# A change to a kernel

A Trainium2 kernel in raw Bass. Each change is traced through the code before it is run; then its result is given, and at the end why.

## The inputs

From the reference program:

~~~python
kernel_name = 'mk_lm_tower_d2_tok_ids512_r4_ac5a49'
~~~

The reference program's inputs, by name, type and shape:

~~~text
x: int32 [64, 128]
L0_tok_emb: float32 [8000, 128]
L0_tok_pos: float32 [1, 1024, 128]
L0_tok_ln1_s: float32 [2, 128]
L0_tok_ln1_b: float32 [2, 128]
L0_tok_Wqk: float32 [2, 128, 128]
L0_tok_Wv: float32 [2, 128, 128]
L0_tok_Wo: float32 [2, 128, 128]
L0_tok_rots: float32 [2, 8, 4, 16, 32]
L0_tok_ln2_s: float32 [2, 128]
L0_tok_ln2_b: float32 [2, 128]
L0_tok_W1: float32 [2, 128, 512]
L0_tok_b1: float32 [2, 512]
L0_tok_W2: float32 [2, 512, 128]
L0_tok_b2: float32 [2, 128]
L0_attn_f_in_proj: float32 [512, 128]
L0_attn_f_conv_w: float32 [256, 1, 2]
L0_attn_f_conv_b: float32 [256]
L0_attn_f_x_proj: float32 [40, 256]
L0_attn_f_dt_w: float32 [256, 8]
L0_attn_f_dt_b: float32 [256]
L0_attn_f_A_log: float32 [256, 16]
L0_attn_f_Dskip: float32 [256]
L0_attn_f_out_proj: float32 [128, 256]
L0_attn_b_in_proj: float32 [512, 128]
L0_attn_b_conv_w: float32 [256, 1, 2]
L0_attn_b_conv_b: float32 [256]
L0_attn_b_x_proj: float32 [40, 256]
L0_attn_b_dt_w: float32 [256, 8]
L0_attn_b_dt_b: float32 [256]
L0_attn_b_A_log: float32 [256, 16]
L0_attn_b_Dskip: float32 [256]
L0_attn_b_out_proj: float32 [128, 256]
L0_attn_ffn_w1: float32 [512, 128]
L0_attn_ffn_b1: float32 [512]
L0_attn_ffn_w2: float32 [128, 512]
L0_attn_ffn_b2: float32 [128]
L0_attn_ln1_g: float32 [128]
L0_attn_ln1_b: float32 [128]
L0_attn_ln2_g: float32 [128]
L0_attn_ln2_b: float32 [128]
L0_ffn_router_w: float32 [128, 8]
L0_ffn_router_b: float32 [8]
L0_ffn_w1: float32 [8, 128, 512]
L0_ffn_b1: float32 [8, 512]
L0_ffn_w2: float32 [8, 512, 128]
L0_ffn_b2: float32 [8, 128]
L1_attn_W_Q: float32 [8, 64, 128]
L1_attn_W_K: float32 [8, 64, 128]
L1_attn_W_V: float32 [8, 64, 128]
L1_attn_W_O: float32 [128, 512]
L1_ffn_and_w1: float32 [160, 160]
L1_ffn_and_b1: float32 [160]
L1_ffn_and_w2: float32 [160, 160]
L1_ffn_and_b2: float32 [160]
L1_ffn_or_w1: float32 [160, 160]
L1_ffn_or_b1: float32 [160]
L1_ffn_or_w2: float32 [160, 160]
L1_ffn_or_b2: float32 [160]
L1_ffn_xor_w1: float32 [160, 160]
L1_ffn_xor_b1: float32 [160]
L1_ffn_xor_w2: float32 [160, 160]
L1_ffn_xor_b2: float32 [160]
~~~

## The kernel

This version passes the check below. Parts that the changes do not touch are left out, as marked.

~~~python
from contextlib import ExitStack
import numpy as np
import concourse.bass as bass
from concourse import mybir
F32 = mybir.dt.float32
BF16 = mybir.dt.bfloat16
I32 = mybir.dt.int32
ALU = mybir.AluOpType
ACT = mybir.ActivationFunctionType
AX_X = mybir.AxisListType.X
NSEQ, L, D = 64, 128, 128
SEQS = 4
T = SEQS * L
NG = NSEQ // SEQS
V = 8000
TH, TDH = 8, 16
DI, DS, DTR = 256, 16, 8
HALVES = DI // 128
NE = 8
FF = 512
NF = FF // 128
AH, ADH = 8, 64
NIB = ((16, 0, 0), (48, 1, 0), (32, 0, 1), (64, 1, 1))
GE, RESULT = 160, 64
OUT_LO, OUT_HI = 80, 96
TINY = 1e-18
ROUND = 12582912.0
END = 1 << 20
BODY_MAIN = 209
TOK0 = 400
TAIL_STEPS = list(range(100, 157)) + list(range(200, 248)) + list(range(300, 325))
TOKEN_STEPS = list(range(TOK0, TOK0 + 72))
DIR, SCAN = 90, 13
WEIGHT = [1.0 for k in range(BODY_MAIN)]
SHARE = [sum(WEIGHT[:k + 1]) / sum(WEIGHT) for k in range(BODY_MAIN)]
BLOB = (
    [("ident", 128), ("mean", 128), ("headsum", 128), ("pos", L),
     ("wqk0", 128), ("wqk1", 128), ("wv0", 128), ("wv1", 128), ("wo0", 128), ("wo1", 128)]
    + [(f"tw1_{l}", FF) for l in range(2)] + [(f"tw2_{l}", FF) for l in range(2)]
    + [(f"{d}in", 2 * DI) for d in "fb"] + [(f"{d}xbc", HALVES * 96) for d in "fb"]
    + [(f"{d}xdt", HALVES * DTR) for d in "fb"] + [(f"{d}dtw", DI) for d in "fb"]
    + [(f"{d}out", HALVES * 128) for d in "fb"] + [(f"{d}alog", HALVES * DS) for d in "fb"]
    + [("mw1", FF), ("mw2", FF)]
    + [("router", NE), ("routerb", NE), ("before", NE * NE), ("ew1", NE * FF), ("ew2", NE * FF)]
    + [("aq", AH * ADH), ("ak", AH * ADH), ("av", AH * ADH), ("ao", 4 * 128), ("keep", 128), ("push", 128)]
    + [("nibval", 64), ("opsel", 64), ("lw1", 3 * 128 + 96), ("lw2", 6 * 128), ("lw2t", 6 * 128)]
)
COLS = (
    ["eps", "one", "tiny", "small", "mask16", "neg16", "c0"]
    + [f"t{n}{l}" for n in ("l1s", "l1b", "l2s", "l2b", "b2") for l in range(2)]
    + [f"tb1_{l}{c}" for l in range(2) for c in range(NF)]
    + [f"{d}{n}{h}" for d in "fb" for n in ("w0", "w1", "cb", "dtb", "dsk") for h in range(HALVES)]
    + [f"mb1_{c}" for c in range(NF)] + ["mb2", "mg1", "mn1", "mg2", "mn2"]
    + [f"eb1_{e}{c}" for e in range(NE) for c in range(NF)] + [f"eb2_{e}" for e in range(NE)]
    + [f"lb1_{o}" for o in range(4)] + [f"lb2_{o}" for o in range(3)] + ["digit"]
)
AT, n = {}, 0
for name, width in BLOB:
    AT[name] = (n, width)
    n += width
NBLOB = n
COL = {name: i for i, name in enumerate(COLS)}
BITS = [("bcast", 2 * DS * 128), ("fieldcum", 128), ("opcode", 128), ("anyop", 128), ("mark", 128)]
BAT, n = {}, 0
for name, width in BITS:
    BAT[name] = (n, width)
    n += width
NBITS = n
def build(nc, ids_d, emb_d, blob_d, cols_d, bits_d, out_d, groups=NG):
    ctx = ExitStack()
    def sb(name, shape, dt=F32):
        return ctx.enter_context(nc.sbuf_tensor(name, shape, dt))
    W = sb("weights", [128, NBLOB])
    COLT = sb("columns", [128, len(COLS)])
    SEL = sb("selections", [128, NBITS], BF16)
    NEGA = sb("neg_a", [128, 2 * HALVES * DS])
    def w(name, rows=128, a=0, n=None, p0=0):
        at, width = AT[name]
        return W[p0:p0 + rows, at + a:at + a + (width if n is None else n)]
    def col(name, rows=128):
        return COLT[0:rows, COL[name]:COL[name] + 1]
    def sel(name, rows=128, a=0, n=128):
        return SEL[0:rows, BAT[name][0] + a:BAT[name][0] + a + n]
    h_next, h_cur = sb("h_next", [128, T]), sb("h_cur", [128, T])
    h1, h1c = sb("h1", [128, T]), sb("h1c", [128, T])
    m_xin, m_xr, m_x1 = sb("m_xin", [128, T]), sb("m_xr", [128, T]), sb("m_x1", [128, T])
    m_xc, m_sq, m_rs = sb("m_xc", [128, T]), sb("m_sq", [128, T]), sb("m_rs", [128, T])
    m_u = sb("m_u", [128, HALVES, T])
    m_g = sb("m_gate", [128, HALVES, T])
    m_dt = sb("m_dt", [128, HALVES, T])
    m_dtu = sb("m_dtu", [128, HALVES, T])
    m_s = [sb(f"m_s{i}", [128, HALVES, T]) for i in range(3)]
    m_e, m_l, m_d = m_s
    hs = m_s[0]
    dbu = [m_s[1], m_s[2]]
    da = sb("decay", [128, 2, HALVES, T])
    hc = sb("h_times_c", [128, 2, HALVES, T])
    bs = sb("b_rows", [128, 2, T])
    bc3 = sb("bc_parts", [96, T], BF16)
    mid = hc[0:96, 0, 0].bitcast(BF16)[:, 0:T]
    dtr = hc[0:DTR, 0, 1]
    side = sb("side", [128, 25, T])
    s_xc, s_sq, s_rs, s_xn = (side[:, i] for i in range(4))
    idx = sb("id_tile", [128, SEQS], I32)
    idxf = sb("ids_f", [128, 2, SEQS])
    idx2 = sb("row_tile", [128, SEQS], I32)
    small = sb("small", [128, 64])
    bank = [ctx.enter_context(nc.psum_tensor(f"bank{i}", [128, T], F32)) for i in range(8)]
    A, B, C = bank[5], bank[6], bank[7]
    class Semaphores(dict):
        def __missing__(self, name):
            self[name] = ctx.enter_context(nc.semaphore(name))
            return self[name]
    s = Semaphores()
    count = {}
    def tick(ins, name):
        count[name] = count.get(name, 0) + 1
        ins.then_inc(s[name], 1)
        return count[name]
    def link(eng, ins, name):
        eng.wait_ge(s[name], tick(ins, name))
    set_up = ExitStack()
    done = {x: set_up.enter_context(nc.semaphore("set_" + x)) for x in ("cols", "bits", "stage", "w", "a", "v0", "v0s", "c0", "nega", "c0s")}
    with nc.Block() as block:
        @block.sync
        def _(sp):
            sp.dma_start(COLT[:, :], cols_d).then_inc(done["cols"], 16)
            stage = m_s[0][:, :, :].rearrange("p a t -> p (a t)")
            for i in range(0, NBITS, 1024):
                k = min(1024, NBITS - i)
                if i:
                    sp.wait_ge(done["bits"], i // 1024)
                sp.dma_start(stage[:, 0:k], bits_d[:, i:i + k]).then_inc(done["stage"], 16)
            sp.dma_start(W[:, :], blob_d).then_inc(done["w"], 16)
        @block.scalar
        def _(act):
            stage = m_s[0][:, :, :].rearrange("p a t -> p (a t)")
            for i in range(0, NBITS, 1024):
                k = min(1024, NBITS - i)
                act.wait_ge(done["stage"], 16 * (i // 1024 + 1))
                nc.scalar.activation(SEL[:, i:i + k], stage[:, 0:k], ACT.Copy).then_inc(done["bits"], 1)
            act.wait_ge(done["w"], 16)
            n = 2 * HALVES * DS
            nc.scalar.activation(NEGA[:, :], W[:, AT["falog"][0]:AT["falog"][0] + n], ACT.Exp).then_inc(done["a"], 1)
        @block.tensor
        def _(pe):
            pe.wait_ge(done["w"], 16)
            pe.wait_ge(done["cols"], 16)
            nc.tensor.matmul(A[:, 0:1], w("wv0"), col("tl1b0"), start=True, stop=True).then_inc(done["v0"], 1)
            pe.wait_ge(done["v0s"], 1)
            nc.tensor.matmul(A[:, 1:2], w("wo0"), small[:, 0:1], start=True, stop=True).then_inc(done["c0"], 1)
        @block.vector
        def _(dve):
            dve.wait_ge(done["a"], 1)
            nc.vector.tensor_scalar(NEGA[:, :], NEGA[:, :], -1.0, None, ALU.mult).then_inc(done["nega"], 1)
            dve.wait_ge(done["v0"], 1)
            nc.vector.tensor_copy(small[:, 0:1], A[:, 0:1]).then_inc(done["v0s"], 1)
            dve.wait_ge(done["c0"], 1)
            nc.vector.tensor_copy(col("c0"), A[:, 1:2]).then_inc(done["c0s"], 1)
    numbers = sorted(x.num for x in done.values())
    nc.vector.sem_clear(range(numbers[0], numbers[-1] + 1))
    nc.all_engine_barrier()
    set_up.close()
    def body(g_token, do_main, do_tail, g_out, do_token):
        count.clear()
        class Steps:
            def __init__(self, parts):
                self.gen = (t for part in parts for t in part)
                self.at = next(self.gen, END)
            def upto(self, t):
                while self.at <= t:
                    self.at = next(self.gen, END)
        def drive(main, token, tail):
            side_steps = (TAIL_STEPS if do_tail else []) + (TOKEN_STEPS if do_token else [])
            q = Steps(([tail()] if do_tail else []) + ([token()] if do_token else []))
            if do_main:
                m = Steps([main()])
                for k in range(BODY_MAIN):
                    m.upto(k)
                    q.upto(side_steps[int(len(side_steps) * SHARE[k]) - 1])
                m.upto(END - 1)
            q.upto(END - 1)
        TQ = 3 if do_tail else 0
        block = nc.Block()
        with block:
            @block.tensor
            def _(pe):
                mm = nc.tensor.matmul
                def ln(p, q, t0, x, ready, bk):
                    yield t0
                    pe.wait_ge(s[ready[0]], ready[1])
                    tick(mm(bk[:, :], w("mean"), x, start=True, stop=True), p + "mean")
                    yield t0 + 3
                    pe.wait_ge(s[p + "sq"], q + 1)
                    tick(mm(bk[:, :], w("mean"), s_sq if p != "m_" else m_sq[:, :], start=True, stop=True), p + "var")
                def ffn(p, q, t0, x, w1, w2, gbuf, hb, yb, ready):
                    for c in range(NF + 1):
                        yield t0 + 2 * c
                        if c == 0:
                            pe.wait_ge(s[ready[0]], ready[1])
                        if c < NF:
                            if c >= 2:
                                pe.wait_ge(s[p + "g"], q * NF + c - 1)
                            tick(mm(hb[c % 2][:, :], w(w1, a=128 * c, n=128), x, start=True, stop=True), p + "h")
                        if c:
                            pe.wait_ge(s[p + "g"], q * NF + c)
                            tick(mm(yb[:, :], w(w2, a=128 * (c - 1), n=128), gbuf[:, (c - 1) % 2],
                                    start=(c == 1), stop=(c == NF)), p + "y")
                def token():
                    emb = side[:, 18]
                    y1, y2 = side[:, 4], side[:, 5]
                    gbuf = side[:, 6:8]
                    yield TOK0 + 2
                    if do_tail:
                        pe.wait_ge(s["f_osb"], 1)
                    for j in range(SEQS):
                        pe.wait_ge(s[f"t_emb{j}"], 16)
                        last = nc.tensor.transpose(A[:, j * L:(j + 1) * L], emb[:, j * D:(j + 1) * D], w("ident"))
                    tick(last, "t_embT")
                    yield from ln("l_", TQ + 0, TOK0 + 4, y1, ("t_y1", 1), A)
                    yield from ffn("t_", 0, TOK0 + 10, s_xn, "tw1_0", "tw2_0", gbuf, (A, B), C, ("l_ln", TQ + 1))
                    yield from ln("l_", TQ + 1, TOK0 + 20, y2, ("t_y2", 1), A)
                    yield TOK0 + 26
                    pe.wait_ge(s["l_ln"], TQ + 2)
                    tick(mm(A[:, :], w("wqk0"), s_xn, start=True, stop=True), "t_q")
                    tick(mm(B[:, :], w("wqk1"), s_xn, start=True, stop=True), "t_q")
                    for j in range(SEQS):
                        last = mm(C[:, j * D:(j + 1) * D], s_xn[:, j * L:(j + 1) * L], w("wv1"), start=True, stop=True)
                    tick(last, "t_v")
                    yield TOK0 + 28
                    for c, bk in enumerate((A, B)):
                        pe.wait_ge(s["t_qsq"], c + 1)
                        tick(mm(bk[:, :], w("headsum"), side[:, 8 + c], start=True, stop=True), "t_n2")
                    qa, ka, E = side[:, 14:16], side[:, 16:18], side[:, 8:10]
                    vaug = side[:, 18:20].rearrange("p a t -> p (a t)")[:, 0:SEQS * TH * 17]\
                        .rearrange("p (j h e) -> p j h e", j=SEQS, h=TH)
                    for it in range(TH + 1):
                        yield TOK0 + 32 + 2 * it
                        if it < TH:
                            c, r = it // 4, slice(32 * (it % 4), 32 * (it % 4) + 32)
                            if it == 0:
                                pe.wait_ge(s["t_ka"], 1)
                            else:
                                pe.wait_ge(s["t_e"], it)
                            for j in range(SEQS):
                                last = mm(A[:, j * L:(j + 1) * L], ka[r, c, j * L:(j + 1) * L],
                                          qa[r, c, j * L:(j + 1) * L], start=True, stop=True)
                            tick(last, "t_s")
                        if it:
                            pe.wait_ge(s["t_e"], it)
                            if it == 1:
                                pe.wait_ge(s["t_va"], 1)
                            for j in range(SEQS):
                                o = C[:, 136 * j + 17 * (it - 1):136 * j + 17 * it] if j < 3 else B[:, 17 * (it - 1):17 * it]
                                last = mm(o, E[:, (it - 1) % 2, j * L:(j + 1) * L], vaug[:, j, it - 1, :],
                                          start=True, stop=True)
                            tick(last, "t_o")
                    yield TOK0 + 51
                    pe.wait_ge(s["t_on"], 1)
                    for j in range(SEQS):
                        last = nc.tensor.transpose(A[:, j * L:(j + 1) * L], side[:, 20, j * D:(j + 1) * D], w("ident"))
                    tick(last, "t_oT")
                    yield TOK0 + 54
                    pe.wait_ge(s["t_oTs"], 1)
                    tick(mm(A[:, :], w("wo1"), side[:, 21], start=True, stop=True), "t_att")
                    yield from ln("l_", TQ + 2, TOK0 + 56, y1, ("t_y1", 2), A)
                    yield from ffn("t_", 1, TOK0 + 62, s_xn, "tw1_1", "tw2_1", gbuf, (A, B), C, ("l_ln", TQ + 3))
                def main():
                    yield from ln("m_", 0, 0, h_cur[:, :], ("m_in", 1), bank[0])
                    for d, dn in enumerate("fb"):
                        t0 = 6 + DIR * d
                        yield t0
                        if d == 0:
                            pe.wait_ge(s["m_ln"], 1)
                        else:
                            pe.wait_ge(s["m_yg"], 1)
                            pe.wait_ge(s["m_hc"], DS)
                            pe.wait_ge(s["m_bs"], DS)
                        for e in range(2 * HALVES):
                            tick(mm(bank[e][:, :], w(dn + "in", a=128 * e, n=128), m_xin[:, :], start=True, stop=True),
                                 "m_xz")
                        yield t0 + 3
                        pe.wait_ge(s["m_u"], 2 * (d + 1))
                        for h in range(HALVES):
                            mm(bank[0][0:96, :], w(dn + "xbc", a=96 * h, n=96), m_u[:, h],
                               start=(h == 0), stop=(h == HALVES - 1))
                        for h in range(HALVES):
                            last = mm(bank[1][0:DTR, :], w(dn + "xdt", a=DTR * h, n=DTR), m_u[:, h],
                                      start=(h == 0), stop=(h == HALVES - 1))
                        tick(last, "m_x")
                        yield t0 + 5
                        pe.wait_ge(s["m_dtr"], d + 1)
                        pe.wait_ge(s["m_gate"], 2 * (d + 1))
                        for h in range(HALVES):
                            tick(mm(bank[2 + h][:, :], w(dn + "dtw", rows=DTR, a=128 * h, n=128), dtr,
                                    start=True, stop=True), "m_dtp")
                        for st in range(DS + 4):
                            n = d * DS + st
                            yield t0 + SCAN + 4 * st
                            if st == 0:
                                pe.wait_ge(s["m_bc"], d + 1)
                                pe.wait_ge(s["m_v"], d + 1)
                            if st < DS:
                                if st:
                                    pe.wait_ge(s["m_bs"], n)
                                tick(mm(bank[2][:, :], sel("bcast", 96, a=128 * st), bc3[:, :], start=True, stop=True),
                                     "m_b")
                            for h in range(HALVES):
                                if 3 <= st < DS + 3:
                                    if h == 0:
                                        pe.wait_ge(s["m_hc"], n - 2)
                                    else:
                                        yield t0 + SCAN + 4 * st + 1
                                    last = mm(bank[h][:, :], w("ident"), hc[:, (st - 3) % 2, h], start=(st == 3),
                                              stop=(st == DS + 2))
                            if 3 <= st < DS + 3:
                                tick(last, "m_y")
                            yield t0 + SCAN + 4 * st + 2
                            if 1 <= st <= DS:
                                if st >= 3:
                                    pe.wait_ge(s["m_hc"], n - 2)
                                tick(mm(bank[3 + (st - 1) % 2][:, :], sel("bcast", 96, a=128 * (DS + st - 1)), bc3[:, :],
                                        start=True, stop=True), "m_c")
                        yield t0 + SCAN + 75
                        pe.wait_ge(s["m_yg"], d + 1)
                        for h in range(HALVES):
                            last = mm(bank[4][:, :], w(dn + "out", a=128 * h, n=128), m_g[:, h],
                                      start=(h == 0), stop=(h == HALVES - 1))
                        tick(last, "m_yo")
                    yield from ln("m_", 1, 186, m_xr[:, :], ("m_xr", 2), bank[0])
                    yield from ffn("mf_", 0, 192, m_x1[:, :], "mw1", "mw2", m_u, (bank[0], bank[1]), bank[2], ("m_ln", 2))
                    yield from ln("m_", 2, 202, m_xr[:, :], ("m_xr", 3), bank[0])
                def tail():
                    h2, h3 = side[:, 4], side[:, 5]
                    yield from ln("l_", 0, 100, h1c[:, :], ("e_in", 1), A)
                    yield 106
                    pe.wait_ge(s["l_ln"], 1)
                    for j in range(SEQS):
                        last = mm(A[:, j * NE:(j + 1) * NE], s_xn[:, j * L:(j + 1) * L], w("router"), start=True, stop=True)
                    tick(last, "e_lg")
                    yield 110
                    pe.wait_ge(s["e_comb"], 1)
                    comb = side[:, 11, 0:SEQS * NE]
                    for j in range(SEQS):
                        last = nc.tensor.transpose(B[0:NE, j * L:(j + 1) * L], comb[:, j * NE:(j + 1) * NE], w("ident"))
                    tick(last, "e_cT")
                    gbuf, cT = side[:, 6:8], side[0:NE, 10]
                    for e in range(NE):
                        yield 112 + e
                        if e == 0:
                            pe.wait_ge(s["e_cTs"], 1)
                        if e >= 2:
                            pe.wait_ge(s["e_cd" if e % 2 else "e_ca"], e // 2)
                        tick(mm((A, C)[e % 2][:, :], w("ident", rows=NE, a=e, n=1).to_broadcast([NE, 128]), cT,
                                start=True, stop=True), "e_cb")
                    for n in range(NE * NF + 2):
                        yield 121 + n
                        if n < NE * NF:
                            if n < 2:
                                pe.wait_ge(s["e_cd" if n % 2 else "e_ca"], 4)
                            else:
                                pe.wait_ge(s["e_g"], n - 1)
                            tick(mm((A, C)[n % 2][:, :], w("ew1", a=128 * n, n=128), s_xn, start=True, stop=True), "e_h")
                        if n >= 2:
                            k = n - 2
                            pe.wait_ge(s["e_g"], k + 1)
                            if k % NF == 0 and k:
                                pe.wait_ge(s["e_t"], k // NF)
                            tick(mm(B[:, :], w("ew2", a=128 * k, n=128), gbuf[:, k % 2],
                                    start=(k % NF == 0), stop=(k % NF == NF - 1)), "e_y")
                    yield from ln("l_", 1, 200, h2, ("e_out", 1), A)
                    q, k, v = side[:, 6:10], side[:, 10:14], side[:, 14:18]
                    for i in range(8):
                        yield 206 + i
                        if i == 0:
                            pe.wait_ge(s["l_ln"], 2)
                        if i >= 2:
                            pe.wait_ge(s["a_ke" if i % 2 else "a_qe"], i // 2)
                        tick(mm((A, B)[i % 2][:, :], w("ak" if i % 2 else "aq", a=128 * (i // 2), n=128), s_xn,
                                start=True, stop=True), "a_qk")
                        if i % 2 == 0:
                            if i:
                                pe.wait_ge(s["a_ve"], i // 2)
                            tick(mm(C[:, :], s_xn[:, i // 2 * L:(i // 2 + 1) * L], w("av"), start=True, stop=True), "a_v")
                    E, ET, zT = (side[:, 19], side[:, 1]), side[:, 20], side[:, 21:25]
                    for i in range(2 * SEQS + 2):
                        yield 216 + 3 * i
                        j, c = i // 2, i % 2
                        if i == 0:
                            pe.wait_ge(s["a_qe"], 4)
                            pe.wait_ge(s["a_ke"], 4)
                        if i < 2 * SEQS:
                            if i:
                                pe.wait_ge(s["a_m"], i)
                            r = slice(64 * c, 64 * c + 64)
                            for pr in range(4):
                                last = mm(A[:, pr * L:(pr + 1) * L], q[r, pr, j * L:(j + 1) * L],
                                          k[r, pr, j * L:(j + 1) * L], start=True, stop=True)
                            tick(last, "a_s")
                        if i >= 2:
                            jj, cc = (i - 2) // 2, (i - 2) % 2
                            pe.wait_ge(s["a_et"], i - 1)
                            if i == 2:
                                pe.wait_ge(s["a_ve"], 4)
                            if cc == 0 and jj:
                                pe.wait_ge(s["a_zc"], jj)
                            for h in range(4):
                                hh = 2 * h + cc
                                last = mm(C[64 * cc:64 * cc + 64, h * L:(h + 1) * L],
                                          v[:, jj, hh * ADH:(hh + 1) * ADH], ET[:, h * L:(h + 1) * L],
                                          start=True, stop=True)
                            tick(last, "a_z")
                        yield 217 + 3 * i
                        if 1 <= i <= 2 * SEQS:
                            pe.wait_ge(s["a_en"], i)
                            if i >= 2:
                                pe.wait_ge(s["a_et"], i - 1)
                            for h in range(4):
                                last = nc.tensor.transpose(B[:, h * L:(h + 1) * L],
                                                           E[(i - 1) % 2][:, h * L:(h + 1) * L], w("ident"))
                            tick(last, "a_T")
                    yield 246
                    pe.wait_ge(s["a_zc"], SEQS)
                    for pr in range(4):
                        last = mm(A[:, :], w("ao", a=128 * pr, n=128), zT[:, pr], start=(pr == 0), stop=(pr == 3))
                    tick(last, "a_o")
                    yield from ln("l_", 2, 300, h3, ("a_out", 1), A)
                    bits = side[:, 22].bitcast(BF16)
                    yield 307
                    pe.wait_ge(s["f_b"], 2)
                    tick(mm(A[:, :], sel("fieldcum"), bits[:, 0:T], start=True, stop=True), "f_cnt")
                    tick(mm(B[:, :], sel("opcode"), bits[:, 0:T], start=True, stop=True), "f_cnt")
                    mm(C[:, :], sel("mark"), bits[:, T:2 * T], start=True, stop=False)
                    tick(mm(C[:, :], sel("anyop"), bits[:, 0:T], start=False, stop=True), "f_cnt")
                    yield 309
                    pe.wait_ge(s["f_mask"], 4)
                    mm(A[0:64, :], w("nibval"), side[:, 14], start=True, stop=False)
                    tick(mm(A[0:64, :], w("opsel"), s_xn, start=False, stop=True), "f_xg")
                    xg = side[:, 18]
                    for i in range(8):
                        yield 311 + i
                        r, o = i // 4, i % 4
                        if i == 0:
                            pe.wait_ge(s["f_xgs"], 1)
                        if i >= 2:
                            pe.wait_ge(s["f_rd" if i % 2 else "f_ra"], i // 2)
                        m = 128 if o < 3 else 96
                        tick(mm((B, C)[i % 2][0:m, :], w("lw1", rows=32, a=128 * o, n=m, p0=32 * r),
                                xg[32 * r:32 * r + 32], start=True, stop=True), "f_h")
                    yield 320
                    pe.wait_ge(s["f_ra"], 4)
                    pe.wait_ge(s["f_rd"], 4)
                    for o, bk in enumerate((A, B, C)):
                        for r in range(2):
                            mm(bk[:, :], w("lw2", a=128 * (2 * o + r), n=128), side[:, 6 + 4 * r + o],
                               start=(r == 0), stop=False)
                            last = mm(bk[:, :], w("lw2t", rows=96, a=128 * (2 * o + r), n=128),
                                      side[0:96, 6 + 4 * r + 3], start=False, stop=(r == 1))
                        tick(last, "f_y")
                    yield 323
                    pe.wait_ge(s["f_out"], 1)
                    for j in range(SEQS):
                        last = nc.tensor.transpose(A[:, j * D:(j + 1) * D], side[:, 14, j * L:(j + 1) * L], w("ident"))
                    tick(last, "f_oT")
                drive(main, token, tail)
            @block.scalar
            def _(act):
                held = [None]
                def af(out, in_, func, **more):
                    if func in (ACT.Exp, ACT.Ln):
                        if held[0] != "exp":
                            act.preload_act_table_set("natural_log_exp_and_others")
                        held[0] = "exp"
                    elif func in (ACT.Gelu, ACT.Gelu_apprx_tanh, ACT.Silu):
                        held[0] = func
                    return nc.scalar.activation(out, in_, func, **more)
                def ln(p, q, t0, bk, xc, sq, rs):
                    yield t0 + 2
                    act.wait_ge(s[p + "xc"], q + 1)
                    tick(af(sq, xc, ACT.Square), p + "sq")
                    yield t0 + 4
                    act.wait_ge(s[p + "var"], q + 1)
                    link(act, af(rs, bk[:, :], ACT.Ln, bias=col("eps")), p + "lnv")
                    tick(af(rs, rs, ACT.Exp, scale=-0.5), p + "rstd")
                def ffn(p, q, t0, func, b1, gbuf, hb):
                    for c in range(NF):
                        yield t0 + 2 * c + 1
                        act.wait_ge(s[p + "h"], q * NF + c + 1)
                        if c >= 2:
                            act.wait_ge(s[p + "y"], q * NF + c - 1)
                        tick(af(gbuf[:, c % 2], hb[c % 2][:, :], func, bias=col(b1 + str(c))), p + "g")
                def token():
                    gbuf = side[:, 6:8]
                    lnb = (A, s_xc, s_sq, s_rs)
                    yield from ln("l_", TQ + 0, TOK0 + 4, *lnb)
                    yield from ffn("t_", 0, TOK0 + 10, ACT.Gelu_apprx_tanh, "tb1_0", gbuf, (A, B))
                    yield from ln("l_", TQ + 1, TOK0 + 20, *lnb)
                    yield TOK0 + 27
                    for c, bk in enumerate((A, B)):
                        act.wait_ge(s["t_q"], c + 1)
                        tick(af(side[:, 6 + c], bk[:, :], ACT.Copy), "t_qs")
                        tick(af(side[:, 8 + c], bk[:, :], ACT.Square), "t_qsq")
                    yield TOK0 + 30
                    act.wait_ge(s["t_n2c"], 2)
                    r = side[:, 12:14]
                    link(act, af(r, side[:, 10:12], ACT.Ln), "t_nrm")
                    link(act, af(r, r, ACT.Exp, scale=0.5), "t_nrm")
                    link(act, af(r, r, ACT.Ln, bias=col("small")), "t_nrm")
                    tick(af(r, r, ACT.Exp, scale=-1.0), "t_r")
                    E = side[:, 8:10]
                    for it in range(TH):
                        yield TOK0 + 33 + 2 * it
                        act.wait_ge(s["t_s"], it + 1)
                        if it >= 2:
                            act.wait_ge(s["t_o"], it - 1)
                        if it == 0:
                            act.wait_ge(s["t_ka"], 1)
                        tick(af(E[:, it % 2], A[:, :], ACT.Exp, scale=0.25), "t_e")
                    yield TOK0 + 52
                    act.wait_ge(s["t_oT"], 1)
                    tick(af(side[:, 21], A[:, :], ACT.Copy), "t_oTs")
                    yield from ln("l_", TQ + 2, TOK0 + 56, *lnb)
                    yield from ffn("t_", 1, TOK0 + 62, ACT.Gelu_apprx_tanh, "tb1_1", gbuf, (A, B))
                def main():
                    lnb = (bank[0], m_xc[:, :], m_sq[:, :], m_rs[:, :])
                    yield from ln("m_", 0, 0, *lnb)
                    for d, dn in enumerate("fb"):
                        t0 = 6 + DIR * d
                        yield t0 + 1
                        for h in range(HALVES):
                            act.wait_ge(s["m_xz"], 4 * d + 3 + h)
                            if d:
                                act.wait_ge(s["m_yo"], d)
                            tick(af(m_g[:, h], bank[2 + h][:, :], ACT.Silu), "m_gate")
                        yield t0 + 2
                        for h in range(HALVES):
                            act.wait_ge(s["m_cv"], 2 * d + h + 1)
                            tick(af(m_u[:, h], m_l[:, h], ACT.Silu), "m_u")
                        yield t0 + 4
                        act.wait_ge(s["m_x"], d + 1)
                        if d:
                            act.wait_ge(s["m_c"], DS * d)
                        tick(af(dtr, bank[1][0:DTR, :], ACT.Copy), "m_dtr")
                        tick(af(bc3[:, :], bank[0][0:96, :], ACT.Copy), "m_b1")
                        yield t0 + 6
                        act.wait_ge(s["m_r1"], d + 1)
                        tick(af(mid, m_xc[0:96, :], ACT.Copy), "m_mid")
                        yield t0 + 7
                        act.wait_ge(s["m_v"], d + 1)
                        link(act, af(m_e[:, :, :], m_dt[:, :, :], ACT.Abs), "m_sp")
                        link(act, af(m_e[:, :, :], m_e[:, :, :], ACT.Exp, scale=-1.0), "m_ex")
                        tick(af(m_d[:, :, :], m_e[:, :, :], ACT.Identity, scale=-0.5, bias=col("one")), "m_lo")
                        tick(af(m_l[:, :, :], m_e[:, :, :], ACT.Ln, bias=col("one")), "m_l1")
                        lo = 1 - d
                        for st in range(DS):
                            n = d * DS + st
                            yield t0 + SCAN + 4 * st + 2
                            act.wait_ge(s["m_b"], n + 1)
                            if n >= 2:
                                act.wait_ge(s["m_dbu"], n - 1)
                            tick(af(bs[:, st % 2], bank[2][:, :], ACT.Copy), "m_bs")
                            if st == 0:
                                act.wait_ge(s["m_dtu"], d + 1)
                            for h in range(HALVES):
                                yield t0 + SCAN + 4 * st + 3 + h
                                if h == 0 and st >= 2:
                                    act.wait_ge(s["m_scan"], n - 1)
                                a = (2 * d + h) * DS + st
                                o = da[:, st % 2, h].rearrange("p (j t) -> p j t", j=SEQS)
                                i = m_dt[:, h].rearrange("p (j t) -> p j t", j=SEQS)
                                last = af(o[:, :, lo:lo + L - 1], i[:, :, lo:lo + L - 1], ACT.Exp,
                                          scale=NEGA[:, a:a + 1])
                            tick(last, "m_da")
                    yield from ln("m_", 1, 186, *lnb)
                    yield from ffn("mf_", 0, 192, ACT.Gelu, "mb1_", m_u, (bank[0], bank[1]))
                    yield from ln("m_", 2, 202, *lnb)
# ... lines 577 to 640 left out
            def _(dve):
                tt, ts, stt = nc.vector.tensor_tensor, nc.vector.tensor_scalar, nc.vector.scalar_tensor_tensor
                def ln(p, q, t0, bk, x, xc, rs, out, g=None, b=None):
                    yield t0 + 1
                    dve.wait_ge(s[p + "mean"], q + 1)
                    tick(tt(xc, x, bk[:, :], ALU.subtract), p + "xc")
                    yield t0 + 5
                    dve.wait_ge(s[p + "rstd"], q + 1)
                    if g is None:
                        link(dve, tt(out, xc, rs, ALU.mult), p + "ln")
                    else:
                        link(dve, tt(out, xc, rs, ALU.mult), p + "lnm")
                        link(dve, ts(out, out, col(g), col(b), ALU.mult, ALU.add), p + "ln")
                def token():
                    y1, y2 = side[:, 4], side[:, 5]
                    yield TOK0
                    dve.wait_ge(s["t_ids"], 16)
                    link(dve, ts(idxf[:, 0], idx[:, :], float(-V), float(V - 1), ALU.max, ALU.min), "t_ix")
                    link(dve, ts(idxf[:, 1], idxf[:, 0], 0.0, float(V), ALU.is_lt, ALU.mult), "t_ix")
                    link(dve, tt(idx2[:, :], idxf[:, 0], idxf[:, 1], ALU.add), "t_rows")
                    yield TOK0 + 3
                    dve.wait_ge(s["t_embT"], 1)
                    pos = w("pos").rearrange("p (a t) -> p a t", a=1).to_broadcast([128, SEQS, L])
                    link(dve, stt(y1.rearrange("p (j t) -> p j t", j=SEQS), A[:, :].rearrange("p (j t) -> p j t", j=SEQS),
                                  col("c0"), pos, ALU.add, ALU.add), "t_y1")
                    lnb = (s_xc, s_rs, s_xn)
                    yield from ln("l_", TQ + 0, TOK0 + 4, A, y1, *lnb, "tl2s0", "tl2b0")
                    yield TOK0 + 19
                    dve.wait_ge(s["t_y"], NF)
                    link(dve, ts(y2, C[:, :], col("tb20"), None, ALU.add), "t_y2")
                    yield from ln("l_", TQ + 1, TOK0 + 20, A, y2, *lnb, "tl1s1", "tl1b1")
                    yield TOK0 + 27
                    vaug = side[:, 18:20].rearrange("p a t -> p (a t)")[:, 0:SEQS * TH * 17]\
                        .rearrange("p (j h e) -> p j h e", j=SEQS, h=TH)
                    dve.wait_ge(s["t_v"], 1)
                    nc.vector.memset(vaug[:, :, :, 16:17], 1.0)
                    for j in range(SEQS):
                        last = nc.vector.tensor_copy(vaug[:, j, :, 0:16],
                                                     C[:, j * D:(j + 1) * D].rearrange("p (h e) -> p h e", h=TH))
                    tick(last, "t_va")
                    yield TOK0 + 29
                    for c, bk in enumerate((A, B)):
                        dve.wait_ge(s["t_n2"], c + 1)
                        tick(ts(side[:, 10 + c], bk[:, :], TINY, None, ALU.max), "t_n2c")
                    yield TOK0 + 31
                    dve.wait_ge(s["t_r"], 1)
                    dve.wait_ge(s["t_qs"], 2)
                    q, n2, r, tmp, qa, ka = (side[:, a:a + 2] for a in (6, 10, 12, 8, 14, 16))
                    link(dve, tt(tmp, n2, r, ALU.mult), "t_kq")
                    link(dve, tt(ka, q, r, ALU.mult), "t_kq")
                    link(dve, stt(qa, tmp, col("mask16"), q, ALU.mult, ALU.add), "t_kq")
                    link(dve, ts(ka, ka, col("neg16"), None, ALU.add), "t_ka")
                    yield TOK0 + 50
                    dve.wait_ge(s["t_o"], TH)
                    on = side[:, 20].rearrange("p (j h e) -> p j h e", j=SEQS, h=TH)
                    rc = small[:, 32:64].rearrange("p (j h e) -> p j h e", j=SEQS, e=1)
                    for j in range(SEQS):
                        o = (C[:, 136 * j:136 * j + 136] if j < 3 else B[:, 0:136]).rearrange("p (h e) -> p h e", h=TH)
                        link(dve, nc.vector.reciprocal(rc[:, j], o[:, :, 16:17]), "t_rc")
                        last = tt(on[:, j], o[:, :, 0:16], rc[:, j].to_broadcast([128, TH, 16]), ALU.mult)
                    tick(last, "t_on")
                    yield TOK0 + 55
                    dve.wait_ge(s["t_att"], 1)
                    link(dve, tt(y1, A[:, :], y1, ALU.add), "t_y1")
                    yield from ln("l_", TQ + 2, TOK0 + 56, A, y1, *lnb, "tl2s1", "tl2b1")
                    yield TOK0 + 71
                    dve.wait_ge(s["t_y"], 2 * NF)
                    link(dve, stt(y2, C[:, :], col("tb21"), y2, ALU.add, ALU.add), "t_y2")
                    link(dve, tt(y2, y1, y2, ALU.add), "t_y2")
                    tick(ts(h_next[:, :], y2, 0.5, None, ALU.mult), "t_out")
                def main():
                    lnb = (m_xc[:, :], m_rs[:, :])
                    yield from ln("m_", 0, 0, bank[0], h_cur[:, :], *lnb, m_xin[:, :])
                    for d, dn in enumerate("fb"):
# ... lines 715 to 749 left out
                        flat = lambda x: x.rearrange("p h t -> p (h t)")[:, ::step]
                        for st in range(DS):
                            yield t0 + SCAN + 4 * st + 8
                            n = d * DS + st
                            dve.wait_ge(s["m_da"], n + 1)
                            dve.wait_ge(s["m_dbu"], n + 1)
                            if n:
                                dve.wait_ge(s["m_hc"], n)
                            tick(nc.vector.tensor_tensor_scan(flat(hs[:, :, :]), flat(da[:, st % 2]),
                                                              flat(dbu[st % 2][:, :, :]), 0.0, ALU.mult, ALU.add),
                                 "m_scan")
                            yield t0 + SCAN + 4 * st + 10
                            dve.wait_ge(s["m_scan"], n + 1)
                            dve.wait_ge(s["m_c"], n + 1)
# ... lines 764 to 766 left out
                            tick(tt(hc[:, st % 2], hs[:, :, :], cb, ALU.mult), "m_hc")
                        yield t0 + SCAN + 74
                        dve.wait_ge(s["m_y"], DS * (d + 1))
                        for h in range(HALVES):
                            last = stt(m_dtu[:, h], m_u[:, h], col(f"{dn}dsk{h}"), bank[h][:, :], ALU.mult, ALU.add)
                        link(dve, last, "m_ys")
                        link(dve, tt(m_g[:, :, :], m_dtu[:, :, :], m_g[:, :, :], ALU.mult), "m_yg")
                        yield t0 + SCAN + 76
                        dve.wait_ge(s["m_yo"], d + 1)
                        link(dve, tt(m_xr[:, :], bank[4][:, :], (m_xr if d else m_xin)[:, :], ALU.add), "m_xr")
# ... lines 777 to 905 left out
            def _(pool):
                def token():
                    yield TOK0 + 1
                    pool.wait_ge(s["t_rows"], 1)
                    if do_tail:
                        pool.wait_ge(s["f_h"], 8)
                    for j in range(SEQS):
                        pool.indirect_dma_start(
                            out=side[:, 18, j * D:(j + 1) * D], out_offset=None, in_=emb_d,
                            in_offset=bass.IndirectOffsetOnAxis(ap=idx2[:, j:j + 1], axis=0)).then_inc(s[f"t_emb{j}"], 16)
                    yield END - 1
                    for j in range(SEQS):
                        pool.wait_ge(s[f"t_emb{j}"], 16)
                    for j in range(SEQS):
                        pool.dma_reset(range(s[f"t_emb{j}"].num, s[f"t_emb{j}"].num + 1))
                def main():
                    for d in range(2):
                        t0 = 6 + DIR * d
                        yield t0 + 9
                        pool.wait_ge(s["m_lo"], d + 1)
                        tick(nc.gpsimd.tensor_tensor(m_d[:, :, :], m_d[:, :, :], m_e[:, :, :], ALU.mult), "m_low")
                        for st in range(DS):
                            yield t0 + SCAN + 4 * st + 4
                            n = d * DS + st
                            if st == 0:
                                pool.wait_ge(s["m_dtu"], d + 1)
                            pool.wait_ge(s["m_bs"], n + 1)
                            if st >= 2:
                                pool.wait_ge(s["m_scan"], n - 1)
                            b = bs[:, st % 2].rearrange("p (a t) -> p a t", a=1).to_broadcast([128, HALVES, T])
                            tick(nc.gpsimd.tensor_tensor(dbu[st % 2][:, :, :], m_dtu[:, :, :], b, ALU.mult), "m_dbu")
                def tail():
                    return iter(())
                drive(main, token, tail)
            @block.sync
            def _(sp):
                if do_token:
                    sp.dma_start(idx[:, :], ids_d[:, bass.ds(g_token * SEQS, SEQS)]).then_inc(s["t_ids"], 16)
                if do_tail:
                    sp.wait_ge(s["f_osb"], 1)
                    sp.dma_start(out_d[bass.ds(g_out * SEQS, SEQS)].rearrange("j t d -> t j d"),
                                 side[:, 23].rearrange("p (j d) -> p j d", j=SEQS)).then_inc(s["f_done"], 16)
                    sp.wait_ge(s["f_done"], 16)
# ... lines 949 to 959 left out
def lay_out(x):
    blob = np.zeros((128, NBLOB), np.float32)
    cols = np.zeros((128, len(COLS)), np.float32)
    bits = np.zeros((128, NBITS), np.float32)
    def put(name, a, p0=0, at=0):
        a = a.reshape(a.shape[0], -1)
        blob[p0:p0 + a.shape[0], AT[name][0] + at:AT[name][0] + at + a.shape[1]] = a
    def chunks(a):
        return a.reshape(-1, 128, a.shape[1]).transpose(1, 0, 2).reshape(128, -1)
    def c(name, a):
        cols[0:np.size(a), COL[name]] = a
# ... lines 971 to 974 left out
    for h in range(TH):
        put(f"wqk{h // 4}", x["L0_tok_Wqk"][1][:, h * TDH:(h + 1) * TDH], at=32 * (h % 4))
    for l in range(2):
        put(f"wv{l}", x["L0_tok_Wv"][l])
# ... lines 979 to 992 left out
    for d in "fb":
# ... lines 994 to 999 left out
        for h in range(HALVES):
            r = slice(128 * h, 128 * h + 128)
            put(d + "xdt", xp[r, 0:DTR], at=DTR * h)
            for k in range(3):
                put(d + "xbc", xp[r, DTR:DTR + 2 * DS], at=96 * h + 32 * k)
            c(f"{d}w0{h}", x[p + "conv_w"][r, 0, 0])
            c(f"{d}w1{h}", x[p + "conv_w"][r, 0, 1])
# ... lines 1007 to 1018 left out
    for e in range(NE):
        put("ew1", x["L0_ffn_w1"][e], at=FF * e)
        put("ew2", chunks(x["L0_ffn_w2"][e]), at=FF * e)
        c(f"eb2_{e}", x["L0_ffn_b2"][e])
        for i in range(NF):
# ... lines 1024 to 1040 left out
    for o, op in enumerate(("and", "or", "xor")):
        p = f"L1_ffn_{op}_"
        w1, w2, b1, b2 = x[p + "w1"], x[p + "w2"][:, RESULT:RESULT + 1], x[p + "b1"], x[p + "b2"]
        for r in range(2):
            for i, feature in enumerate((0, 1, 44, 45, 46)):
                put("lw1", w1[feature:feature + 1, 0:128], p0=32 * r + i, at=128 * o)
                put("lw1", w1[feature:feature + 1, 128:GE], p0=32 * r + i, at=3 * 128 + 32 * o)
            first = (OUT_LO, OUT_HI)[r]
            put("lw2", np.repeat(w2[0:128], 16, axis=1), at=128 * (2 * o + r) + first)
            put("lw2t", np.repeat(w2[128:GE], 16, axis=1), p0=32 * o, at=128 * (2 * o + r) + first)
        c(f"lb1_{o}", b1[0:128])
        cols[32 * o:32 * o + 32, COL["lb1_3"]] = b1[128:GE]
# ... lines 1053 to 1055 left out
    c("digit", digit)
    def bit(name, a, at=0):
        bits[0:a.shape[0], BAT[name][0] + at:BAT[name][0] + at + a.shape[1]] = a
    for i in range(2 * DS):
        m = np.zeros((96, 128))
        m[[i, 32 + i, 64 + i]] = 1.0
        bit("bcast", m, at=128 * i)
    bit("fieldcum", cum)
    m = np.zeros((128, 128))
# ... lines 1065 to 1073 left out
def kernel(**inputs):
# ... lines 1075 to 1081 left out
    args = [nc.dram_tensor(k, a.shape, mybir.dt.from_np(a.dtype), kind="ExternalInput").ap() for k, a in arrays.items()]
    out = nc.dram_tensor("out", (NSEQ, L, D), F32, kind="ExternalOutput").ap()
# ... lines 1084 to 1087 left out
~~~

## The check

Each version is built for the chip and then run in the instruction-level simulator with its race detector on. The run must end, and the outputs must be finite and agree with the reference within bounds. A version can fail by a data race, a semaphore race, a deadlock, NaN or inf, wrong values, a read of memory that it has not written, or a refusal by the build. The simulator fills memory that was never written with NaN and refuses most reads of bytes that still belong to an earlier tile.

## Change 1, to the kernel above

~~~diff
--- before.py
+++ after.py
@@ -169,7 +169,9 @@
                 self.at = next(self.gen, END)
             def upto(self, t):
                 while self.at <= t:
+                    at = self.at
                     self.at = next(self.gen, END)
+                    assert self.at >= at, "steps out of order"
         def drive(main, token, tail):
             side_steps = (TAIL_STEPS if do_tail else []) + (TOKEN_STEPS if do_token else [])
             q = Steps(([tail()] if do_tail else []) + ([token()] if do_token else []))
@@ -177,7 +179,9 @@
                 m = Steps([main()])
                 for k in range(BODY_MAIN):
                     m.upto(k)
-                    q.upto(side_steps[int(len(side_steps) * SHARE[k]) - 1])
+                    share = int(len(side_steps) * SHARE[k])
+                    if share:
+                        q.upto(side_steps[share - 1])
                 m.upto(END - 1)
             q.upto(END - 1)
         TQ = 3 if do_tail else 0
@@ -294,7 +298,7 @@
                         for h in range(HALVES):
                             tick(mm(bank[2 + h][:, :], w(dn + "dtw", rows=DTR, a=128 * h, n=128), dtr,
                                     start=True, stop=True), "m_dtp")
-                        for st in range(DS + 4):
+                        for st in range(DS + 3):
                             n = d * DS + st
                             yield t0 + SCAN + 4 * st
                             if st == 0:
@@ -315,8 +319,8 @@
                                               stop=(st == DS + 2))
                             if 3 <= st < DS + 3:
                                 tick(last, "m_y")
-                            yield t0 + SCAN + 4 * st + 2
                             if 1 <= st <= DS:
+                                yield t0 + SCAN + 4 * st + 2
                                 if st >= 3:
                                     pe.wait_ge(s["m_hc"], n - 2)
                                 tick(mm(bank[3 + (st - 1) % 2][:, :], sel("bcast", 96, a=128 * (DS + st - 1)), bc3[:, :],
~~~

### Trace

1. The diff, hunk by hunk.
 - `Steps.upto` gains `assert self.at >= at`, a build-time test on every engine's step sequence. It touches no buffer.
 - `drive` skips `q.upto` while `share` is 0. This alters the issue order of main against tail and token on every engine.
 - The PE scan loop goes from `DS + 4` to `DS + 3` trips (indices `st`, `n`; banks 0 to 4).
 - The PE yield at `4 * st + 2` moves inside `if 1 <= st <= DS`. Semaphore `m_c` and banks 3 and 4 are nearby.

2. Does trip `st` = 19 hold work? `m_b` needs `st < 16`, `m_y` needs `3 <= st < 19`, and `m_c` needs `st <= 16`. All are false at 19, so no matmul or tick is lost. The last `m_y` is trip 18 with `stop=(st == DS + 2)`, and 16 ticks per direction remain for DVE's `m_y, DS * (d + 1)`.

3. Does the moved yield change an instruction? For `st` = 0, 17 and 18 nothing followed it before the next yield. For `st` 1 to 16 it still precedes the `m_hc` wait and the `m_c` matmul. Nothing else moves.

4. Are PE main steps monotone? Direction 0, t0 = 6: 6, 9, 11, 19, then 23, 25 and so on. Trip 3 gives 31, 32, 33; trip 16 gives 83, 84, 85; trip 18 gives 91, 92; then 94. Previously trip 19 gave 95 and 97 before 94, which the assert would reject. Direction 1 starts at 96 and ends at 184; then 186, 189, 192 to 200, 202, 205. Monotone.

5. Other printed sequences.
 - ACT main: 2, 4, 7, 8, 10, 12, 13, then 21, 22, 23, 25 up to 83; then 97 up to 173, 188 to 206.
 - Pool main: 15, 23 to 83, 105 to 173.
 - DVE's printed scan: 27, 29 up to 87, 89, then 93, 95.
 - PE tail: 100 to 154, 200 to 246, 300 to 323.
 - PE token: 402 to 470; ACT token 406 to 469; DVE token 400 to 471; Pool token 401, then `END - 1`.
 - The final move to `END` also satisfies the assert, and an exhausted generator skips the loop. The ACT tail, DVE tail and part of DVE main are left out, so their order is not shown.

6. What did `share` = 0 do before? With both side parts, 130 + 72 = 202 steps; at k = 0, int(202/209) = 0, so index -1 drained all side work up to 471 straight after main step 0. Now k = 0 issues none, k = 1 issues step 100, k = 104 gives share 101, and k = 208 gives 202. Main and side now really interleave. An empty side list also no longer indexes -1.

7. Can interleaving deadlock? All engines use the same key, so a cycle needs a wait on the same step or a later one. Scan offsets from t0 + 13 for trip `st`: `m_b` at 4st waits `m_bs` from 4st-2. ACT `bs` at 4st+2 waits dbu index `st`-2, from 4st-4. `da` at 4st+3 waits scan `st`-2 from 4st. DVE scan at 4st+8 waits `m_da` and `m_dbu` from 4st+4. `hc` at 4st+10 waits `m_c` from 4st+6. PE `m_y` at 4st waits `hc` `st`-3, from 4st-2. All go forward.

8. Direction ends: DVE 93 waits PE 92, PE 94 waits `m_yg` of 93, DVE 95 waits `m_yo` of 94. Formerly `m_yo` came out at 97, a backward edge; it is now closed. PE 96 waits step 93 work, and ACT 97 waits `m_yo`.

9. Side chain: PE 402 waits Pool 401, whose `f_h` 8 comes from PE 318. DVE 431 waits ACT 430 and 427; PE 432 waits DVE 431; ACT exp at 433+2it waits `t_o` from 430+2it; DVE 450 waits PE 448. Forward throughout.

10. New race between parts? Apart from the constants, printed side work uses `side`, `small`, `idx*`, `h1c`, `h_next` and `A`, `B`, `C` (banks 5 to 7); printed main uses banks 0 to 4, `m_*`, `h_cur`, `hc`, `bs`, `bc3` and `da`. `h_next` is written by `t_out`, now later than before. Its copy into `h_cur` is left out. Semaphore names are split: `l_`, `t_`, `e_`, `a_`, `f_` against `m_`, `mf_`; tail and token share `l_` in unchanged order through `TQ`.

11. ACT tables: could interleaved Silu or Gelu leave `held` stale? `held` follows build order, which is ACT's issue order, and Exp or Ln after them reaches `preload_act_table_set`. The Trainium skill's ScalarE page says the tables are loaded per set and that the back end places the needed loads. Closed.

12. Forecast: the printed lines support a pass. The riskiest new behaviour is the real interleaving, closed by the forward waits and separate banks; the residual risk is an unseen DVE or ACT step that is out of order or waits backward.

Verdict before the run: it passes the check (chance of passing: 80 in 100).

### Result

The version passed the check.

## Why change 1 passed

A near version deadlocked:

~~~text
DeadlockException: Deadlock detected!
simulate(): machine quiescent with 7 timeline(s) still parked — deadlock:
  Core 0: PE waits for DVE, DVE waits for PE.
  The program has branches, so an instruction said to be still to come may never run.
  Core 0: PE is stuck at I-2289 (EventSemaphore, just before kernel.py:421): a_en (Sem217) is 5 and must be >= 6. DVE I-3536 (TensorTensor, kernel.py:851) adds 1 on each pass of its loop, and DVE is stuck in that loop at I-3638; 23 more instructions would add to it.
[cut]
~~~

From that version to this one:

~~~diff
--- before.py
+++ after.py
@@ -170,5 +170,7 @@
             def upto(self, t):
                 while self.at <= t:
+                    at = self.at
                     self.at = next(self.gen, END)
+                    assert self.at >= at, "steps out of order"
         def drive(main, token, tail):
             side_steps = (TAIL_STEPS if do_tail else []) + (TOKEN_STEPS if do_token else [])
@@ -297,5 +299,5 @@
                             tick(mm(bank[2 + h][:, :], w(dn + "dtw", rows=DTR, a=128 * h, n=128), dtr,
                                     start=True, stop=True), "m_dtp")
-                        for st in range(DS + 4):
+                        for st in range(DS + 3):
                             n = d * DS + st
                             yield t0 + SCAN + 4 * st
@@ -318,6 +320,6 @@
                             if 3 <= st < DS + 3:
                                 tick(last, "m_y")
-                            yield t0 + SCAN + 4 * st + 2
                             if 1 <= st <= DS:
+                                yield t0 + SCAN + 4 * st + 2
                                 if st >= 3:
                                     pe.wait_ge(s["m_hc"], n - 2)
~~~

The riskiest place is the end of each PE scan. DVE main waits for `m_yo` at step 95, ahead of its later side work. PE must therefore issue the out-projection before side work that needs DVE. With `range(DS + 3)` and the yield inside `if 1 <= st <= DS`, direction 0 ends 91, 92, 94, so `m_yo` is issued at k = 94.

The near version's empty trip `st` = 19 yielded 95 and 97 before 94. `upto` stops at 97, which holds `m_yo` back until k = 97. With both side parts present, k = 95 reaches side step 234 and k = 96 reaches 235. Step 235 is the PE transpose that waits for `a_en` >= 6 (217 + 3·6). PE parks there before `m_yo`. The message shows `a_en` at 5 and DVE stuck inside its loop; that DVE's parked wait is the one on `m_yo` is likely, since the message does not name it. Direction 1 had the same inversion, 187 before 184.

The kernel before change 1 had these yields too. There `side_steps[-1]` at k = 0 drained all side work first, so no side wait stood between. The deciding rule comes from the code: each queue issues in order, and a held-back producer must not sit behind a wait that needs work standing behind its consumer's wait in the consumer's queue.

On a chip. No chip run of this version is shown, and a pass in the simulator leaves that open.

The trace in hindsight. Step 8 decided it, with step 4's recount: the old order put `m_yo` at 97 against the DVE wait at 95, and step 6 explained why that begins to matter once main and side interleave. Recounted numbers hold: 202 side steps, shares 0, 1, 101 and 202, scan offsets and direction ends. Step 9's "Forward throughout" covers only token edges and the `f_h` edge into them; the tail attention chain around `a_en` was not followed, and its DVE half is left out. Steps 5 and 10 also rested on left-out lines, as the trace says. The pass settles that the hidden sequences satisfy the assert and that the interleaving neither deadlocks nor races in the simulator.

To carry over. When a step-keyed scheduler starts to interleave two streams on in-order queues, list every generator's yields, empty trips included, and check that none exceeds a later one, because a too-large key delays a producer behind the other stream's waits.
